# A change to a kernel

A Trainium2 kernel in raw Bass. Each change is traced through the code before it is run; then its result is given, and at the end why.

## The kernel

This version passes the check below.

~~~python
import concourse.bass as bass
from concourse import mybir
from contextlib import ExitStack
def xattn_ffn_kernel(nc, x, ctx_in, w_q, w_qk, w_kv, w_v, route_w, a_w, b_w, out):
    f32, f16 = mybir.dt.float32, mybir.dt.float16
    ALU, ACT, AX = mybir.AluOpType, mybir.ActivationFunctionType, mybir.AxisListType
    NB, P, E = x.shape
    LQ = w_q.shape[1]
    L = w_kv.shape[1]
    H = w_qk.shape[1] // L
    HD = w_v.shape[1] // H
    NX, R, _ = a_w.shape
    ER = NX * R
    HR = ER + NX
    C = E // P
    HC = C // 2
    BANK = 512
    G4 = 4
    NG = H // G4
    OB = BANK // (HD + 1)
    OM = H - 2 * OB
    EPS = 1e-5
    WS = 16.0
    KS = 32.0
    BS = 64.0
    MS = 64.0
    SOFT = 1.0 / (WS * L ** 0.5)
    FS = 1.0 / (WS * BS)
    WARM = 36
    RING = 4
    FIRST, LAST, LOOP = -1, NB + 1, (4, NB - 4)
    with ExitStack() as stack:
        def sb(name, shape, dt):
            return stack.enter_context(nc.sbuf_tensor(name, shape, dt))
        def pb(name, shape):
            return stack.enter_context(nc.psum_tensor(name, shape, f32))
        def sem(name):
            return stack.enter_context(nc.semaphore(name))
        wq = sb("wq", [P, C, LQ], f32)
        wkv_f = sb("wkv_f", [P, C, L], f32)
        wkv_hi = sb("wkv_hi", [P, C, L], f16)
        wkv_lo = sb("wkv_lo", [P, C, L], f16)
        wqk_f = sb("wqk_f", [P, C, 2, L], f32)
        wqk_hi = sb("wqk_hi", [P, C, 2 * L], f16)
        wqk_lo = sb("wqk_lo", [P, C, 2 * L], f16)
        wv_f = sb("wv_f", [P, E], f32)
        wv_hi = sb("wv_hi", [P, E], f16)
        wv_st = sb("wv_st", [P, E], f16)
        a_f = sb("a_f", [P, E], f32)
        r_f = sb("r_f", [NX, E], f32)
        ar = sb("ar", [P, C, HR], f32)
        b_f = sb("b_f", [P, NX, C, R], f32)
        b_p = sb("b_p", [P, C, NX, R], f32)
        b_hi = sb("b_hi", [P, E], f16)
        b_lo = sb("b_lo", [P, E], f16)
        ident = sb("ident", [P, P], f32)
        pick = sb("pick", [H, H, P], f16)
        prefer = sb("prefer", [P, NX], f32)
        mhalf = sb("mhalf", [P, 1], f32)
        x_sb = sb("x_sb", [P, RING, E], f32)
        c_sb = sb("c_sb", [P, RING, E], f32)
        xn = sb("xn", [P, 2, E], f32)
        xT = sb("xT", [P, C, P], f32)
        c_hi = sb("c_hi", [P, C, P], f16)
        c_lo = sb("c_lo", [P, C, P], f16)
        k_f = sb("k_f", [P, 2, L], f32)
        q_hi = sb("q_hi", [P, P], f16)
        q_lo = sb("q_lo", [P, P], f16)
        k_hi = sb("k_hi", [P, 2, P], f16)
        k_lo = sb("k_lo", [P, 2, P], f16)
        g_hi = sb("g_hi", [P, 2, C, P], f16)
        g_lo = sb("g_lo", [P, 2, C, P], f16)
        v_hi = sb("v_hi", [P, 2, H, HD + 1], f16)
        v_lo = sb("v_lo", [P, 2, H, HD + 1], f16)
        nmax = sb("nmax", [P, H], f32)
        nmaxT = sb("nmaxT", [H, P], f16)
        prob = sb("prob", [P, NG, BANK], f32)
        p_hi = sb("p_hi", [P, NG, BANK], f16)
        p_lo = sb("p_lo", [P, NG, BANK], f16)
        rsum = sb("rsum", [P, H], f32)
        o_sb = sb("o_sb", [P, 2, E], f32)
        y_sb = sb("y_sb", [P, RING, E], f32)
        yn = sb("yn", [P, 2, E], f32)
        yT = sb("yT", [P, C, P], f32)
        h_sb = sb("h_sb", [P, HR], f32)
        top = sb("top", [P, 4], f32)
        tie = sb("tie", [P, NX], f32)
        rw = sb("rw", [P, NX], f32)
        wh = sb("wh", [P, NX, R], f32)
        w_hi = sb("w_hi", [P, P], f16)
        w_lo = sb("w_lo", [P, P], f16)
        o_out = sb("o_out", [P, 2, E], f32)
        bn = sb("bn", [P, 2, 2, 6], f32)
        mv = sb("mv", [P, 2, 2, 2], f32)
        ln = sb("ln", [P, 2, 3], f32)
        T = pb("T", [P, 2, BANK])
        S = pb("S", [P, BANK])
        D = pb("D", [P, 2, BANK])
        O = pb("O", [P, 2, BANK])
        M = pb("M", [P, BANK])
        x_in = [sem(f"x_in{n}") for n in range(RING)]
        c_in = [sem(f"c_in{n}") for n in range(RING)]
        wq_in, wkv_in, wqk_in, wv_in, a_in, b_in = (sem(n) for n in (
            "wq_in", "wkv_in", "wqk_in", "wv_in", "a_in", "b_in"))
        consts, apart = sem("consts"), sem("apart")
        wqk_ready, wvh_ready, wv_ready = sem("wqk_ready"), sem("wvh_ready"), sem("wv_ready")
        a_tr, a_ready, r_tr, r_ready = sem("a_tr"), sem("a_ready"), sem("r_tr"), sem("r_ready")
        b_scaled, b_tr, bhi_ready, b_ready = sem("b_scaled"), sem("b_tr"), sem("bhi_ready"), sem("b_ready")
        x_bn2, y_bn2, x_stat, y_stat = sem("x_bn2"), sem("y_bn2"), sem("x_stat"), sem("y_stat")
        x_ln, y_ln = sem("x_ln"), sem("y_ln")
        xn_ready, yn_ready, y_ready2 = sem("xn_ready"), sem("yn_ready"), sem("y_ready2")
        xT_mm2, xT_ready2 = sem("xT_mm2"), sem("xT_ready2")
        cT_mm2, chi_ready2, clo_ready2 = sem("cT_mm2"), sem("chi_ready2"), sem("clo_ready2")
        wkv_ready, k_mm, k_ready = sem("wkv_ready"), sem("k_mm"), sem("k_ready")
        yT_mm2, yT0_ready, yT1_ready = sem("yT_mm2"), sem("yT0_ready"), sem("yT1_ready")
        q_mm, qhi_ready, qlo_ready = sem("q_mm"), sem("qhi_ready"), sem("qlo_ready")
        kT_mm, khi_ready, klo_ready = sem("kT_mm"), sem("khi_ready"), sem("klo_ready")
        g_mm2, ghi_ready2, glo_ready2 = sem("g_mm2"), sem("ghi_ready2"), sem("glo_ready2")
        v_mm2, vhi_ready2, vlo_ready2 = sem("v_mm2"), sem("vhi_ready2"), sem("vlo_ready2")
        s_mm4, max_ready4 = sem("s_mm4"), sem("max_ready4")
        nT_mm, nT_ready = sem("nT_mm"), sem("nT_ready")
        d_mm4, phi_ready4, exp_ready4, plo_ready4 = sem("d_mm4"), sem("phi_ready4"), sem("exp_ready4"), sem("plo_ready4")
        pv_mm4, om_ready, o_ready = sem("pv_mm4"), sem("om_ready"), sem("o_ready")
        h_mm, h_ready, wh_ready = sem("h_mm"), sem("h_ready"), sem("wh_ready")
        wT_mm, whi_ready, wlo_ready = sem("wT_mm"), sem("whi_ready"), sem("wlo_ready")
        f_mm2, out_ready2 = sem("f_mm2"), sem("out_ready2")
        stored = [sem(f"stored{n}") for n in range(2)]
        o_step2, route4, pool_chain = sem("o_step2"), sem("route4"), sem("pool_chain")
        def live(b):
            return not isinstance(b, int) or 0 <= b < NB
        def at(i, n):
            return isinstance(i, int) and i == n
        def wait(eng, s, n):
            if not isinstance(n, int) or n > 0:
                eng.wait_ge(s, n)
        def wait_apart(eng, s, n):
            wait(eng, s, n)
            eng.sem_inc(apart, 1)
        def arrived(eng, s, b, m, ring):
            eng.wait_ge(s[m], (16 // ring) * (b - m) + 16)
        def in_chunks(bank):
            return bank.rearrange("p (c t) -> p c t", t=P)
        def b_chunks(b, k):
            return b[:].rearrange("p (t c) -> p c t", c=C)[:, k * HC:(k + 1) * HC, :]
        def pipeline(eng, iteration, first=FIRST, loop=LOOP, last=LAST):
            for i in range(first, loop[0]):
                iteration(i, i % RING)
            with eng.Fori(loop[0], loop[1] - RING + 1, RING) as i0:
                for n in range(RING):
                    iteration(i0 + n, (loop[0] + n) % RING)
            for i in range(loop[1], last + 1):
                iteration(i, i % RING)
        block = stack.enter_context(nc.Block())
        @block.sync
        def _(sp):
            def load(b, m):
                sp.dma_start(x_sb[:, m, :], x[b, :, :]).then_inc(x_in[m], 16)
                sp.dma_start(c_sb[:, m, :], ctx_in[b, :, :]).then_inc(c_in[m], 16)
            load(0, 0)
            sp.dma_start(wq[:], w_q.rearrange("(c p) n -> p c n", p=P)).then_inc(wq_in, 16)
            sp.dma_start(wkv_f[:], w_kv.rearrange("(c p) n -> p c n", p=P)).then_inc(wkv_in, 16)
            qk = w_qk.rearrange("p (t c l) -> p t c l", t=2, l=L)
            for t in range(2):
                sp.dma_start(wqk_f[:, :, t, :], qk[:, t, :, :]).then_inc(wqk_in, 16)
            sp.dma_start(x_sb[:, 1, :], x[1, :, :]).then_inc(x_in[1], 16)
            for t in range(2):
                sp.dma_start(wv_f[t * L:(t + 1) * L, :], w_v).then_inc(wv_in, 16)
            sp.dma_start(c_sb[:, 1, :], ctx_in[1, :, :]).then_inc(c_in[1], 16)
            sp.dma_start(a_f[:], a_w.rearrange("e r d -> (e r) d")).then_inc(a_in, 16)
            sp.dma_start(r_f[:], route_w).then_inc(a_in, 16)
            sp.dma_start(b_f[:], b_w.rearrange("e (p c) r -> p e c r", p=P)).then_inc(b_in, 16)
            load(2, 2)
            def iteration(i, m):
                b = i + 3
                if live(b):
                    wait(sp, y_stat, i)
                    load(b, (m + 3) % RING)
                b = i - 2
                if live(b):
                    sp.wait_ge(out_ready2, 2 * b + 2)
                    sp.dma_start(out[b, :, :], o_out[:, m % 2, :]).then_inc(stored[m % 2], 16)
            pipeline(sp, iteration, first=0, loop=(2, 10))
            for n in range(2):
                sp.wait_ge(stored[n], 16 * (NB // 2))
        @block.gpsimd
        def _(pool):
            chain = [0]
            def link(ins):
                chain[0] += 1
                ins.then_inc(pool_chain, 1)
                pool.wait_ge(pool_chain, chain[0])
            link(nc.gpsimd.memset(ident[:], 0.0))
            nc.gpsimd.affine_select(out=ident[:], in_=ident[:], compare_op=ALU.not_equal, fill=1.0, base=0,
                                    pattern=[[-1, P]], channel_multiplier=1).then_inc(consts, 1)
            link(nc.gpsimd.memset(mhalf[:], -0.5))
            link(nc.gpsimd.memset(pick[:], 0.0))
            nc.gpsimd.affine_select(out=pick[:], in_=pick[:], compare_op=ALU.not_equal, fill=MS, base=0,
                                    pattern=[[-1, H], [0, P]], channel_multiplier=1).then_inc(consts, 1)
            for e in range(NX):
                nc.gpsimd.memset(prefer[:, e:e + 1], float(NX - e)).then_inc(consts, 1)
            nc.gpsimd.memset(v_hi[:, :, :, HD:HD + 1], WS).then_inc(consts, 1)
            nc.gpsimd.memset(v_lo[:, :, :, HD:HD + 1], 0.0).then_inc(consts, 1)
            def normalise(dst, src, stat, which, b, ln_step, done):
                wait_apart(pool, done, b)
                part = ln[:, which, :]
                nc.gpsimd.tensor_scalar(part[:, 1:2], stat[:, 1:2], 1.0, EPS, ALU.mult, ALU.add).then_inc(ln_step, 1)
                nc.gpsimd.tensor_scalar(part[:, 0:1], stat[:, 0:1], -1.0, 0.0, ALU.mult, ALU.add).then_inc(ln_step, 1)
                wait_apart(pool, ln_step, 3 * b + 1)
                nc.gpsimd.tensor_tensor(part[:, 2:3], part[:, 1:2], mhalf[:], ALU.pow).then_inc(ln_step, 1)
                wait_apart(pool, ln_step, 3 * b + 3)
                nc.gpsimd.tensor_scalar(dst, src, part[:, 0:1], part[:, 2:3], ALU.add, ALU.mult).then_inc(done, 1)
            def iteration(i, m):
                def low(g):
                    pool.wait_ge(exp_ready4, NG * i + g + 1)
                    wait(pool, pv_mm4, NG * (i - 1) + g + 1)
                    nc.gpsimd.tensor_tensor(p_lo[:, g, :], prob[:, g, :], p_hi[:, g, :],
                                            ALU.subtract).then_inc(plo_ready4, 1)
                if live(i):
                    low(0)
                b = i - 1
                if live(b):
                    pool.wait_ge(o_ready, b + 1)
                    wait(pool, out_ready2, 2 * (b - 1))
                    for k in range(2):
                        half = slice(k * BANK, (k + 1) * BANK)
                        nc.gpsimd.tensor_tensor(y_sb[:, (m - 1) % RING, half], x_sb[:, (m - 1) % RING, half],
                                                o_sb[:, (m - 1) % 2, half], ALU.add).then_inc(y_ready2, 1)
                if live(i):
                    low(1)
                if live(b):
                    pool.wait_ge(y_stat, b + 1)
                    wait(pool, yT_mm2, 2 * (b - 1))
                    normalise(yn[:, (m - 1) % 2, :], y_sb[:, (m - 1) % RING, :], mv[:, 1, (m - 1) % 2, :],
                              1, b, y_ln, yn_ready)
                if live(i):
                    low(2)
                b = i + 2
                if live(b):
                    pool.wait_ge(x_stat, b + 1)
                    wait(pool, xT_mm2, 2 * (b - 1))
                    normalise(xn[:, m % 2, :], x_sb[:, (m + 2) % RING, :], mv[:, 0, m % 2, :],
                              0, b, x_ln, xn_ready)
                if live(i):
                    low(3)
                if at(i, FIRST):
                    wait_apart(pool, b_in, 16)
                    nc.gpsimd.tensor_scalar(b_p[:].rearrange("p c e r -> p e c r"), b_f[:], BS, 0.0,
                                            ALU.mult, ALU.add).then_inc(b_scaled, 1)
            pipeline(pool, iteration, first=FIRST - 1)
        @block.vector
        def _(dve):
            def half_statistics(src, which, b, k, step, done):
                if k == 0:
                    wait(dve, done, b)
                nc.vector.bn_stats(bn[:, which, k, :], src[:, k * BANK:(k + 1) * BANK]).then_inc(step, 1)
            def statistics(which, b, slot, step, done):
                wait_apart(dve, step, 2 * b + 2)
                nc.vector.bn_aggr(mv[:, which, slot, :], bn[:, which, :, :]).then_inc(done, 1)
            def iteration(i, m):
                def maximum(g):
                    dve.wait_ge(s_mm4, NG * (i + 1) + g + 1)
                    h0 = C * (g % 2) + G4 * (g // 2)
                    nc.vector.tensor_reduce(nmax[:, h0:h0 + G4], S[:].rearrange("p (h t) -> p h t", t=P),
                                            AX.X, ALU.max, negate=True).then_inc(max_ready4, 1)
                b = i - 1
                if live(b):
                    dve.wait_ge(pv_mm4, NG * b + NG)
                    wait(dve, y_ready2, 2 * (b - 1))
                    om = S[:, 0:OM * (HD + 1)].rearrange("p (h d) -> p h d", h=OM)
                    oe = O[:, :, 0:OB * (HD + 1)].rearrange("p k (h d) -> p k h d", h=OB)
                    slot = o_sb[:, (m - 1) % 2, :]
                    nc.vector.reciprocal(rsum[:, 2 * OB:H], om[:, :, HD]).then_inc(o_step2, 1)
                    re = rsum[:, 0:2 * OB].rearrange("p (k h) -> p k h", k=2)
                    nc.vector.reciprocal(re, oe[:, :, :, HD]).then_inc(o_step2, 1)
                    dve.wait_ge(o_step2, 2 * b + 2)
                    nc.vector.tensor_tensor(
                        slot[:, 2 * OB * HD:E].rearrange("p (h d) -> p h d", h=OM), om[:, :, 0:HD],
                        rsum[:, 2 * OB:H].unsqueeze(2).broadcast_to([P, OM, HD]), ALU.mult).then_inc(om_ready, 1)
                    nc.vector.tensor_tensor(
                        slot[:, 0:2 * OB * HD].rearrange("p (k h d) -> p k h d", k=2, h=OB), oe[:, :, :, 0:HD],
                        re.unsqueeze(3).broadcast_to([P, 2, OB, HD]), ALU.mult).then_inc(o_ready, 1)
                b = i - 2
                if live(b):
                    dve.wait_ge(whi_ready, b + 1)
                    wait(dve, f_mm2, 2 * b)
                    nc.vector.scalar_tensor_tensor(w_lo[:], M[:, 0:P], WS, w_hi[:], ALU.mult,
                                                   ALU.subtract).then_inc(wlo_ready, 1)
                if at(i, FIRST):
                    dve.wait_ge(wkv_in, 16)
                    dve.wait_ge(wkv_ready, 1)
                    nc.vector.scalar_tensor_tensor(wkv_lo[:], wkv_f[:], KS, wkv_hi[:],
                                                   ALU.mult, ALU.subtract).then_inc(wkv_ready, 1)
                    dve.wait_ge(wqk_in, 32)
                    dve.wait_ge(wqk_ready, 1)
                    nc.vector.scalar_tensor_tensor(wqk_lo[:], wqk_f[:].rearrange("p c t l -> p c (t l)"), WS,
                                                   wqk_hi[:], ALU.mult, ALU.subtract).then_inc(wqk_ready, 1)
                def x_statistics(b):
                    arrived(dve, x_in, b, (m + 2) % RING, RING)
                    wait(dve, xn_ready, b - 1)
                    for k in range(2):
                        half_statistics(x_sb[:, (m + 2) % RING, :], 0, b, k, x_bn2, x_stat)
                    statistics(0, b, m % 2, x_bn2, x_stat)
                if live(i + 2) and not at(i, FIRST):
                    x_statistics(i + 2)
                b = i - 1
                if live(b):
                    dve.wait_ge(y_ready2, 2 * b + 1)
                    half_statistics(y_sb[:, (m - 1) % RING, :], 1, b, 0, y_bn2, y_stat)
                b, s = i + 1, (m + 1) % 2
                if live(b):
                    wait(dve, k_mm, b)
                    for k in range(2):
                        dve.wait_ge(chi_ready2, 2 * b + k + 1)
                        nc.vector.tensor_tensor(c_lo[:, k * HC:(k + 1) * HC, :], T[:, k, :].rearrange(
                            "p (j t) -> p j t", t=P), c_hi[:, k * HC:(k + 1) * HC, :],
                            ALU.subtract).then_inc(clo_ready2, 1)
                    dve.wait_ge(qhi_ready, b + 1)
                    wait(dve, g_mm2, 2 * b)
                    nc.vector.tensor_tensor(q_lo[:], M[:, 0:P], q_hi[:], ALU.subtract).then_inc(qlo_ready, 1)
                if at(i, FIRST):
                    x_statistics(i + 2)
                b = i - 1
                if live(b):
                    dve.wait_ge(y_ready2, 2 * b + 2)
                    half_statistics(y_sb[:, (m - 1) % RING, :], 1, b, 1, y_bn2, y_stat)
                    wait(dve, yn_ready, b - 1)
                    statistics(1, b, (m - 1) % 2, y_bn2, y_stat)
                b = i + 1
                if live(b):
                    wait(dve, d_mm4, NG * (b - 1))
                    for k in range(2):
                        dve.wait_ge(ghi_ready2, 2 * b + k + 1)
                        nc.vector.tensor_tensor(g_lo[:, s, k * HC:(k + 1) * HC, :], T[:, k, :].rearrange(
                            "p (j t) -> p j t", t=P), g_hi[:, s, k * HC:(k + 1) * HC, :],
                            ALU.subtract).then_inc(glo_ready2, 1)
                    dve.wait_ge(khi_ready, b + 1)
                    nc.vector.tensor_tensor(k_lo[:, s, :], M[:, 0:P], k_hi[:, s, :],
                                            ALU.subtract).then_inc(klo_ready, 1)
                if at(i, FIRST):
                    dve.wait_ge(wv_in, 32)
                    dve.wait_ge(wvh_ready, 1)
                    nc.vector.scalar_tensor_tensor(wv_st[L:P, :], wv_f[L:P, :], WS, wv_hi[L:P, :],
                                                   ALU.mult, ALU.subtract).then_inc(wv_ready, 1)
                if live(i + 1):
                    wait(dve, nT_mm, i + 1)
                    maximum(0)
                b = i - 1
                if live(b):
                    dve.wait_ge(yT_mm2, 2 * b + 2)
                    wait(dve, h_mm, b)
                    nc.vector.tensor_copy(yT[:, HC:C, :], T[:, 1, :].rearrange(
                        "p (j t) -> p j t", t=P)).then_inc(yT1_ready, 1)
                b = i + 1
                if live(b):
                    maximum(1)
                    maximum(2)
                    wait(dve, pv_mm4, NG * (b - 1))
                    for k in range(2):
                        dve.wait_ge(vhi_ready2, 2 * b + k + 1)
                        hs = slice(k * (H // 2), (k + 1) * (H // 2))
                        nc.vector.tensor_tensor(v_lo[:, s, hs, 0:HD], T[:, k, :].rearrange(
                            "p (h d) -> p h d", d=HD), v_hi[:, s, hs, 0:HD], ALU.subtract).then_inc(vlo_ready2, 1)
                    maximum(3)
                b = i - 1
                if live(b):
                    dve.wait_ge(h_ready, b + 1)
                    wait(dve, wT_mm, b)
                    logits = h_sb[:, ER:HR]
                    nc.vector.tensor_reduce(top[:, 0:1], logits, AX.X, ALU.max).then_inc(route4, 1)
                    dve.wait_ge(route4, 4 * b + 1)
                    nc.vector.scalar_tensor_tensor(tie[:], logits, top[:, 0:1], prefer[:], ALU.is_equal,
                                                   ALU.mult).then_inc(route4, 1)
                    dve.wait_ge(route4, 4 * b + 2)
                    nc.vector.tensor_reduce(top[:, 1:2], tie[:], AX.X, ALU.max).then_inc(route4, 1)
                    dve.wait_ge(route4, 4 * b + 3)
                    nc.vector.tensor_scalar(rw[:], tie[:], top[:, 1:2], top[:, 0:1], ALU.is_equal,
                                            ALU.mult).then_inc(route4, 1)
                    dve.wait_ge(route4, 4 * b + 4)
                    nc.vector.tensor_tensor(wh[:], h_sb[:, 0:ER].rearrange("p (e r) -> p e r", e=NX),
                                            rw[:].unsqueeze(2).broadcast_to([P, NX, R]),
                                            ALU.mult).then_inc(wh_ready, 1)
                b = i - 2
                if live(b):
                    wait(dve, stored[m % 2], 8 * (b - m % 2))
                    for k in range(2):
                        dve.wait_ge(f_mm2, 2 * b + k + 1)
                        half = slice(k * BANK, (k + 1) * BANK)
                        nc.vector.scalar_tensor_tensor(o_out[:, m % 2, half], T[:, k, :], FS,
                                                       y_sb[:, (m - 2) % RING, half], ALU.mult,
                                                       ALU.add).then_inc(out_ready2, 1)
                if at(i, FIRST):
                    for k in range(2):
                        dve.wait_ge(bhi_ready, k + 1)
                        nc.vector.tensor_tensor(b_chunks(b_lo, k), in_chunks(O[:, k, :]), b_chunks(b_hi, k),
                                                ALU.subtract).then_inc(b_ready, 1)
            dve.wait_ge(consts, 1 + 1 + NX + 2)
            pipeline(dve, iteration, first=FIRST - 1)
        @block.scalar
        def _(act):
            act.wait_ge(wkv_in, 16)
            nc.scalar.activation(wkv_hi[:], wkv_f[:], ACT.Copy, scale=KS).then_inc(wkv_ready, 1)
            def copy_out(dst, mm, free, free_n, done, b):
                wait(act, free, free_n)
                for k in range(2):
                    act.wait_ge(mm, 2 * b + k + 1)
                    nc.scalar.activation(dst[:, k * HC:(k + 1) * HC, :], T[:, k, :].rearrange(
                        "p (j t) -> p j t", t=P), ACT.Copy).then_inc(done, 1)
            def exps(b, g, between=None):
                act.wait_ge(d_mm4, NG * b + g + 1)
                wait(act, pv_mm4, NG * (b - 1) + g + 1)
                nc.scalar.activation(p_hi[:, g, :], D[:, g % 2, :], ACT.Exp, scale=SOFT).then_inc(phi_ready4, 1)
                if between:
                    between()
                nc.scalar.activation(prob[:, g, :], D[:, g % 2, :], ACT.Exp, scale=SOFT).then_inc(exp_ready4, 1)
            def iteration(i, m):
                s = (m + 1) % 2
                b = i - 2
                if live(b):
                    act.wait_ge(wT_mm, b + 1)
                    wait(act, f_mm2, 2 * b)
                    nc.scalar.activation(w_hi[:], M[:, 0:P], ACT.Copy, scale=WS).then_inc(whi_ready, 1)
                if live(i + 1):
                    copy_out(xT, xT_mm2, q_mm, i + 1, xT_ready2, i + 1)
                if at(i, FIRST):
                    act.wait_ge(wqk_in, 32)
                    nc.scalar.activation(wqk_hi[:], wqk_f[:].rearrange("p c t l -> p c (t l)"), ACT.Copy,
                                         scale=WS).then_inc(wqk_ready, 1)
                if live(i):
                    exps(i, 1)
                b = i + 1
                if live(b):
                    copy_out(c_hi, cT_mm2, k_mm, b, chi_ready2, b)
                    act.wait_ge(q_mm, b + 1)
                    wait(act, g_mm2, 2 * b)
                    nc.scalar.activation(q_hi[:], M[:, 0:P], ACT.Copy).then_inc(qhi_ready, 1)
                if live(i):
                    exps(i, 2)
                if live(b):
                    act.wait_ge(k_mm, b + 1)
                    wait(act, kT_mm, b)
                    nc.scalar.activation(k_f[:], M[:, 0:L].unsqueeze(1).broadcast_to([P, 2, L]), ACT.Copy,
                                         scale=1.0 / KS).then_inc(k_ready, 1)
                    wait(act, d_mm4, NG * (b - 1))
                    wait(act, v_mm2, 2 * (b - 1))
                    for k in range(2):
                        act.wait_ge(g_mm2, 2 * b + k + 1)
                        nc.scalar.activation(g_hi[:, s, k * HC:(k + 1) * HC, :], T[:, k, :].rearrange(
                            "p (j t) -> p j t", t=P), ACT.Copy).then_inc(ghi_ready2, 1)
                    act.wait_ge(kT_mm, b + 1)
                    nc.scalar.activation(k_hi[:, s, :], M[:, 0:P], ACT.Copy).then_inc(khi_ready, 1)
                if at(i, FIRST):
                    act.wait_ge(wv_in, 32)
                    nc.scalar.activation(wv_hi[L:P, :], wv_f[L:P, :], ACT.Copy, scale=WS).then_inc(wvh_ready, 1)
                    nc.scalar.activation(wv_st[0:L, :], wv_f[0:L, :], ACT.Copy, scale=WS).then_inc(wv_ready, 1)
                    for k in range(2):
                        act.wait_ge(a_tr, k + 1)
                        nc.scalar.activation(ar[:, k * HC:(k + 1) * HC, 0:ER], in_chunks(D[:, k, :]),
                                             ACT.Copy).then_inc(a_ready, 1)
                def copy_yT0():
                    act.wait_ge(yT_mm2, 2 * i - 1)
                    wait(act, h_mm, i - 1)
                    nc.scalar.activation(yT[:, 0:HC, :], T[:, 0, :].rearrange(
                        "p (j t) -> p j t", t=P), ACT.Copy).then_inc(yT0_ready, 1)
                if live(i):
                    exps(i, 3, copy_yT0 if live(i - 1) else None)
                elif live(i - 1):
                    copy_yT0()
                if live(b):
                    wait(act, pv_mm4, NG * (b - 1))
                    for k in range(2):
                        act.wait_ge(v_mm2, 2 * b + k + 1)
                        nc.scalar.activation(v_hi[:, s, k * (H // 2):(k + 1) * (H // 2), 0:HD], T[:, k, :].rearrange(
                            "p (h d) -> p h d", d=HD), ACT.Copy).then_inc(vhi_ready2, 1)
                if live(i - 1):
                    act.wait_ge(h_mm, i)
                    wait(act, wh_ready, i - 1)
                    nc.scalar.activation(h_sb[:], M[:, 0:HR], ACT.Copy).then_inc(h_ready, 1)
                if at(i, FIRST):
                    act.wait_ge(r_tr, 1)
                    nc.scalar.activation(ar[:, :, ER:HR], O[:, 0, 0:C * NX].rearrange("p (c e) -> p c e", e=NX),
                                         ACT.Copy).then_inc(r_ready, 1)
                    for k in range(2):
                        act.wait_ge(b_tr, k + 1)
                        nc.scalar.activation(b_chunks(b_hi, k), in_chunks(O[:, k, :]),
                                             ACT.Copy).then_inc(bhi_ready, 1)
                if live(b):
                    act.wait_ge(nT_mm, b + 1)
                    wait(act, d_mm4, NG * b)
                    nc.scalar.activation(nmaxT[:], M[0:H, 0:P], ACT.Copy, scale=1.0 / MS).then_inc(nT_ready, 1)
                if live(b):
                    exps(b, 0)
            pipeline(act, iteration)
        @block.tensor
        def _(pe):
            def transposes(chunk, mm, free=None, banks=T):
                for c in range(C):
                    if c % HC == 0 and free:
                        free(c // HC)
                    last = nc.tensor.transpose(banks[:, c // HC, (c % HC) * P:(c % HC + 1) * P], chunk(c), ident[:])
                    if c % HC == HC - 1:
                        last.then_inc(mm, 1)
            def chunks_of(src):
                return lambda c: src[:, c * P:(c + 1) * P]
            def scores(b, m, g):
                if at(b, 0) and g == 0:
                    pe.wait_ge(a_ready, 2)
                if g == 0:
                    pe.wait_ge(klo_ready, b + 1)
                    pe.wait_ge(glo_ready2, 2 * b + 2)
                wait(pe, exp_ready4, NG * b + g - 1)
                s, j0 = m % 2, G4 * (g // 2)
                rows = slice(L * (g % 2), L * (g % 2 + 1))
                d = D[:, g % 2, :]
                hi = g_hi[rows, s, j0:j0 + G4, :].rearrange("p j t -> p (j t)")
                lo = g_lo[rows, s, j0:j0 + G4, :].rearrange("p j t -> p (j t)")
                nc.tensor.matmul(d, k_hi[rows, s, :], hi, start=True, stop=False)
                nc.tensor.matmul(d, k_hi[rows, s, :], lo, start=False, stop=False)
                nc.tensor.matmul(d, k_lo[rows, s, :], hi, start=False, stop=False)
                if g == 0:
                    pe.wait_ge(nT_ready, b + 1)
                for n in range(G4):
                    last = nc.tensor.matmul(d[:, n * P:(n + 1) * P], pick[:, C * (g % 2) + j0 + n, :], nmaxT[:],
                                            start=False, stop=(n == G4 - 1))
                last.then_inc(d_mm4, 1)
            def outputs(b, m, g):
                if at(b, 0) and g == 0:
                    pe.wait_ge(b_ready, 2)
                if g == 0:
                    pe.wait_ge(vlo_ready2, 2 * b + 2)
                    wait(pe, o_ready, b)
                if g == NG - 1 and live(b + 1):
                    pe.wait_ge(max_ready4, NG * (b + 1) + NG)
                pe.wait_ge(plo_ready4, NG * b + g + 1)
                for n in range(G4):
                    h = C * (g % 2) + G4 * (g // 2) + n
                    bank = S if h >= 2 * OB else O[:, h // OB, :]
                    col = (h % OB) * (HD + 1)
                    o = bank[:, col:col + HD + 1]
                    hi, lo = p_hi[:, g, n * P:(n + 1) * P], p_lo[:, g, n * P:(n + 1) * P]
                    nc.tensor.matmul(o, hi, v_hi[:, m % 2, h, :], start=True, stop=False)
                    nc.tensor.matmul(o, hi, v_lo[:, m % 2, h, :], start=False, stop=False)
                    last = nc.tensor.matmul(o, lo, v_hi[:, m % 2, h, :], start=False, stop=True)
                last.then_inc(pv_mm4, 1)
            def maxima(b, m, g):
                if g == 0:
                    pe.wait_ge(khi_ready, b + 1)
                    pe.wait_ge(ghi_ready2, 2 * b + 2)
                wait(pe, max_ready4, NG * b + g)
                if g == 0:
                    wait(pe, om_ready, b - 1)
                rows = slice(L * (g % 2), L * (g % 2 + 1))
                for n in range(G4):
                    last = nc.tensor.matmul(S[:, n * P:(n + 1) * P], g_hi[rows, m % 2, G4 * (g // 2) + n, :],
                                            k_hi[rows, m % 2, :], start=True, stop=True)
                last.then_inc(s_mm4, 1)
            def experts(b, k):
                pe.wait_ge(yT1_ready if k else yT0_ready, b + 1)
                for c in range(k * HC, (k + 1) * HC):
                    last = nc.tensor.matmul(M[:, 0:HR], yT[:, c, :], ar[:, c, :], start=(c == 0), stop=(c == C - 1))
                if k == 1:
                    last.then_inc(h_mm, 1)
            def iteration(i, m):
                n1, n1s = i + 1, (m + 1) % 2
                b = i - 2
                if live(b):
                    pe.wait_ge(wh_ready, b + 1)
                    if live(i):
                        pe.wait_ge(nT_ready, i + 1)
                    else:
                        wait(pe, h_ready, min(i - 1, NB))
                    nc.tensor.transpose(M[:, 0:P], wh[:].rearrange("p e r -> p (e r)"), ident[:]).then_inc(wT_mm, 1)
                if live(n1):
                    pe.wait_ge(xn_ready, n1 + 1)
                    def free(k):
                        wait(pe, vlo_ready2, 2 * i + k + 1)
                        if not isinstance(i, int) or i >= 3:
                            pe.wait_ge(out_ready2, 2 * (i - 3) + k + 1)
                    transposes(chunks_of(xn[:, n1s, :]), xT_mm2, None if at(i, FIRST) else free)
                if live(i):
                    scores(i, m, 1)
                if live(n1):
                    arrived(pe, c_in, n1, (m + 1) % RING, RING)
                    transposes(chunks_of(c_sb[:, (m + 1) % RING, :]), cT_mm2,
                               lambda k: pe.wait_ge(xT_ready2, 2 * n1 + k + 1))
                    if live(i - 2):
                        pe.wait_ge(wlo_ready, i - 1)
                    else:
                        wait(pe, nT_ready, n1)
                    if at(i, FIRST):
                        pe.wait_ge(wq_in, 16)
                    for c in range(C):
                        last = nc.tensor.matmul(M[:, 0:P], wq[:, c, :], xT[:, c, :], start=(c == 0), stop=(c == C - 1))
                    last.then_inc(q_mm, 1)
                if live(i):
                    outputs(i, m, 0)
                    scores(i, m, 2)
                if live(n1):
                    pe.wait_ge(clo_ready2, 2 * n1 + 2)
                    if at(i, FIRST):
                        pe.wait_ge(wkv_ready, 2)
                    pe.wait_ge(qlo_ready, n1 + 1)
                    for c in range(C):
                        k = M[:, 0:L]
                        nc.tensor.matmul(k, c_hi[:, c, :], wkv_hi[:, c, :], start=(c == 0), stop=False)
                        nc.tensor.matmul(k, c_hi[:, c, :], wkv_lo[:, c, :], start=False, stop=False)
                        last = nc.tensor.matmul(k, c_lo[:, c, :], wkv_hi[:, c, :], start=False, stop=(c == C - 1))
                    last.then_inc(k_mm, 1)
                    if at(i, FIRST):
                        pe.wait_ge(wqk_ready, 2)
                    for j in range(C):
                        g = T[:, j // HC, (j % HC) * P:(j % HC + 1) * P]
                        nc.tensor.matmul(g, wqk_hi[:, j, :], q_hi[:], start=True, stop=False)
                        nc.tensor.matmul(g, wqk_hi[:, j, :], q_lo[:], start=False, stop=False)
                        last = nc.tensor.matmul(g, wqk_lo[:, j, :], q_hi[:], start=False, stop=True)
                        if j % HC == HC - 1:
                            last.then_inc(g_mm2, 1)
                    pe.wait_ge(k_ready, n1 + 1)
                    nc.tensor.transpose(M[:, 0:P], k_f[:].rearrange("p t l -> p (t l)"), ident[:]).then_inc(kT_mm, 1)
                if live(i):
                    outputs(i, m, 1)
                    scores(i, m, 3)
                if live(n1):
                    maxima(n1, m + 1, 0)
                if at(i, FIRST):
                    pe.wait_ge(a_in, 32)
                    transposes(chunks_of(a_f), a_tr, banks=D)
                if live(i - 1):
                    pe.wait_ge(yn_ready, i)
                    def free(k):
                        if live(n1):
                            pe.wait_ge(glo_ready2, 2 * n1 + k + 1)
                        else:
                            pe.wait_ge(out_ready2, 2 * (i - 3) + k + 1)
                    transposes(chunks_of(yn[:, n1s, :]), yT_mm2, free)
                if live(n1):
                    maxima(n1, m + 1, 1)
                if at(i, FIRST):
                    for c in range(C):
                        last = nc.tensor.transpose(O[:, 0, c * NX:(c + 1) * NX], r_f[:, c * P:(c + 1) * P],
                                                   ident[0:NX, 0:NX])
                    last.then_inc(r_tr, 1)
                if live(i):
                    outputs(i, m, 2)
                if live(i - 1):
                    if live(n1):
                        pe.wait_ge(klo_ready, n1 + 1)
                    else:
                        pe.wait_ge(wlo_ready, i - 1)
                    if at(i, 1):
                        pe.wait_ge(r_ready, 1)
                    experts(i - 1, 0)
                if live(n1):
                    maxima(n1, m + 1, 2)
                    pe.wait_ge(klo_ready, n1 + 1)
                    if at(i, FIRST):
                        pe.wait_ge(wv_ready, 2)
                    for k in range(2):
                        if live(i - 1):
                            pe.wait_ge(yT1_ready if k else yT0_ready, i)
                        else:
                            pe.wait_ge(glo_ready2, 2 * n1 + k + 1)
                        half = slice(k * BANK, (k + 1) * BANK)
                        nc.tensor.matmul(T[:, k, :], k_hi[:, n1s, :], wv_st[:, half], start=True, stop=False)
                        nc.tensor.matmul(T[:, k, :], k_lo[:, n1s, :], wv_st[:, half], start=False,
                                         stop=True).then_inc(v_mm2, 1)
                if live(n1):
                    maxima(n1, m + 1, 3)
                if at(i, FIRST):
                    pe.wait_ge(b_scaled, 1)
                    pe.wait_ge(r_ready, 1)
                    transposes(lambda c: b_p[:, c, :, :].rearrange("p e r -> p (e r)"), b_tr, banks=O)
                if live(i - 1):
                    experts(i - 1, 1)
                def ffn(k):
                    if live(n1):
                        pe.wait_ge(vlo_ready2, 2 * n1 + k + 1)
                    elif live(i - 1):
                        pe.wait_ge(yT1_ready if k else yT0_ready, i)
                    else:
                        pe.wait_ge(out_ready2, 2 * (i - 3) + k + 1)
                    half = slice(k * BANK, (k + 1) * BANK)
                    nc.tensor.matmul(T[:, k, :], w_hi[:], b_hi[:, half], start=True, stop=False)
                    nc.tensor.matmul(T[:, k, :], w_hi[:], b_lo[:, half], start=False, stop=False)
                    nc.tensor.matmul(T[:, k, :], w_lo[:], b_hi[:, half], start=False, stop=True).then_inc(f_mm2, 1)
                if live(i - 2):
                    pe.wait_ge(wlo_ready, i - 1)
                    ffn(0)
                    ffn(1)
                if live(i):
                    outputs(i, m, 3)
                if live(n1):
                    pe.wait_ge(max_ready4, NG * n1 + NG)
                    if live(i - 1):
                        pe.wait_ge(h_ready, i)
                    else:
                        pe.wait_ge(klo_ready, n1 + 1)
                    nc.tensor.transpose(M[0:H, 0:P], nmax[:], ident[:]).then_inc(nT_mm, 1)
                if live(n1):
                    scores(n1, m + 1, 0)
            pe.wait_ge(consts, 1)
            for n in range(WARM):
                nc.tensor.transpose(O[:, 0, 0:P], ident[:], ident[:])
            pe.wait_ge(consts, 1 + 1 + NX + 2)
            pipeline(pe, iteration)
_INS = ['x', 'ctx_4096', 'L0_xattn_Wq_d', 'L0_xattn_W_qk', 'L0_xattn_Wkv_d', 'L0_xattn_Wv_u',
        'L0_ffn_route_w', 'L0_ffn_A', 'L0_ffn_Bw']
_OUTS = [((16, 128, 1024), 'float32')]
def kernel(**inputs):
    import numpy as _np
    import concourse.bacc as _bacc
    from concourse import mybir as _mybir
    from concourse.bass_utils import run_bass_kernel_spmd as _run
    nc = _bacc.Bacc("TRN2", target_bir_lowering=False, num_devices=1)
    arrays, args = {}, []
    for name in _INS:
        a = _np.ascontiguousarray(inputs[name])
        arrays[f"in_{name}_dram"] = a
        args.append(nc.dram_tensor(f"in_{name}_dram", a.shape, _mybir.dt.from_np(a.dtype), kind="ExternalInput").ap())
    for i, (shape, dtype) in enumerate(_OUTS):
        dt = _mybir.dt.from_np(_np.dtype(dtype))
        args.append(nc.dram_tensor(f"out_{i}_dram", shape, dt, kind="ExternalOutput").ap())
    xattn_ffn_kernel(nc, *args)
    r = _run(nc, [arrays], core_ids=[0])
    return r.results[0]["out_0_dram"]
~~~

## The check

Each version is built for the chip and then run in the instruction-level simulator with its race detector on. The run must end, and the outputs must be finite and agree with the reference within bounds. A version can fail by a data race, a semaphore race, a deadlock, NaN or inf, wrong values, a read of memory that it has not written, or a refusal by the build. The simulator fills memory that was never written with NaN and refuses most reads of bytes that still belong to an earlier tile.

## Change 1, to the kernel above

~~~diff
--- before.py
+++ after.py
@@ -215,24 +215,25 @@
                     wait(pool, pv_mm4, NG * (i - 1) + g + 1)
                     nc.gpsimd.tensor_tensor(p_lo[:, g, :], prob[:, g, :], p_hi[:, g, :],
                                             ALU.subtract).then_inc(plo_ready4, 1)
-                if live(i):
+                low_here = live(i) and not at(i, NB - 1)
+                if low_here:
                     low(0)
                 b = i - 1
-                if live(b):
+                if live(b) and not at(i, NB):
                     pool.wait_ge(o_ready, b + 1)
-                    wait(pool, out_ready2, 2 * (b - 1))
+                    wait(pool, out_ready2, 2 * (b - 2))
                     for k in range(2):
                         half = slice(k * BANK, (k + 1) * BANK)
                         nc.gpsimd.tensor_tensor(y_sb[:, (m - 1) % RING, half], x_sb[:, (m - 1) % RING, half],
                                                 o_sb[:, (m - 1) % 2, half], ALU.add).then_inc(y_ready2, 1)
-                if live(i):
+                if low_here:
                     low(1)
                 if live(b):
                     pool.wait_ge(y_stat, b + 1)
                     wait(pool, yT_mm2, 2 * (b - 1))
                     normalise(yn[:, (m - 1) % 2, :], y_sb[:, (m - 1) % RING, :], mv[:, 1, (m - 1) % 2, :],
                               1, b, y_ln, yn_ready)
-                if live(i):
+                if low_here:
                     low(2)
                 b = i + 2
                 if live(b):
@@ -240,7 +241,7 @@
                     wait(pool, xT_mm2, 2 * (b - 1))
                     normalise(xn[:, m % 2, :], x_sb[:, (m + 2) % RING, :], mv[:, 0, m % 2, :],
                               0, b, x_ln, xn_ready)
-                if live(i):
+                if low_here:
                     low(3)
                 if at(i, FIRST):
                     wait_apart(pool, b_in, 16)
@@ -262,13 +263,17 @@
                     h0 = C * (g % 2) + G4 * (g // 2)
                     nc.vector.tensor_reduce(nmax[:, h0:h0 + G4], S[:].rearrange("p (h t) -> p h t", t=P),
                                             AX.X, ALU.max, negate=True).then_inc(max_ready4, 1)
-                b = i - 1
-                if live(b):
+                def low(g):
+                    dve.wait_ge(exp_ready4, NG * i + g + 1)
+                    wait(dve, pv_mm4, NG * (i - 1) + g + 1)
+                    nc.vector.tensor_tensor(p_lo[:, g, :], prob[:, g, :], p_hi[:, g, :],
+                                            ALU.subtract).then_inc(plo_ready4, 1)
+                def attention_output(b, n):
                     dve.wait_ge(pv_mm4, NG * b + NG)
                     wait(dve, y_ready2, 2 * (b - 1))
                     om = S[:, 0:OM * (HD + 1)].rearrange("p (h d) -> p h d", h=OM)
                     oe = O[:, :, 0:OB * (HD + 1)].rearrange("p k (h d) -> p k h d", h=OB)
-                    slot = o_sb[:, (m - 1) % 2, :]
+                    slot = o_sb[:, n % 2, :]
                     nc.vector.reciprocal(rsum[:, 2 * OB:H], om[:, :, HD]).then_inc(o_step2, 1)
                     re = rsum[:, 0:2 * OB].rearrange("p (k h) -> p k h", k=2)
                     nc.vector.reciprocal(re, oe[:, :, :, HD]).then_inc(o_step2, 1)
@@ -279,6 +284,17 @@
                     nc.vector.tensor_tensor(
                         slot[:, 0:2 * OB * HD].rearrange("p (k h d) -> p k h d", k=2, h=OB), oe[:, :, :, 0:HD],
                         re.unsqueeze(3).broadcast_to([P, 2, OB, HD]), ALU.mult).then_inc(o_ready, 1)
+                def y_half(b, n, k):
+                    dve.wait_ge(y_ready2, 2 * b + k + 1)
+                    half_statistics(y_sb[:, n % RING, :], 1, b, k, y_bn2, y_stat)
+                def y_both(b, n):
+                    wait(dve, yn_ready, b - 1)
+                    statistics(1, b, n % 2, y_bn2, y_stat)
+                if live(i - 1) and not at(i, NB):
+                    attention_output(i - 1, m - 1)
+                if at(i, NB - 1):
+                    low(0)
+                    low(1)
                 b = i - 2
                 if live(b):
                     dve.wait_ge(whi_ready, b + 1)
@@ -302,10 +318,10 @@
                     statistics(0, b, m % 2, x_bn2, x_stat)
                 if live(i + 2) and not at(i, FIRST):
                     x_statistics(i + 2)
-                b = i - 1
-                if live(b):
-                    dve.wait_ge(y_ready2, 2 * b + 1)
-                    half_statistics(y_sb[:, (m - 1) % RING, :], 1, b, 0, y_bn2, y_stat)
+                if live(i - 1) and not at(i, NB):
+                    y_half(i - 1, m - 1, 0)
+                if at(i, NB - 1):
+                    low(2)
                 b, s = i + 1, (m + 1) % 2
                 if live(b):
                     wait(dve, k_mm, b)
@@ -319,12 +335,17 @@
                     nc.vector.tensor_tensor(q_lo[:], M[:, 0:P], q_hi[:], ALU.subtract).then_inc(qlo_ready, 1)
                 if at(i, FIRST):
                     x_statistics(i + 2)
-                b = i - 1
-                if live(b):
-                    dve.wait_ge(y_ready2, 2 * b + 2)
-                    half_statistics(y_sb[:, (m - 1) % RING, :], 1, b, 1, y_bn2, y_stat)
-                    wait(dve, yn_ready, b - 1)
-                    statistics(1, b, (m - 1) % 2, y_bn2, y_stat)
+                if live(i - 1) and not at(i, NB):
+                    y_half(i - 1, m - 1, 1)
+                    y_both(i - 1, m - 1)
+                if at(i, NB - 1):
+                    low(3)
+                    attention_output(i, m)
+                    dve.wait_ge(o_ready, i + 1)
+                    for k in range(2):
+                        half = slice(k * BANK, (k + 1) * BANK)
+                        nc.vector.tensor_tensor(y_sb[:, m, half], x_sb[:, m, half], o_sb[:, m % 2, half],
+                                                ALU.add).then_inc(y_ready2, 1)
                 b = i + 1
                 if live(b):
                     wait(dve, d_mm4, NG * (b - 1))
@@ -341,6 +362,10 @@
                     dve.wait_ge(wvh_ready, 1)
                     nc.vector.scalar_tensor_tensor(wv_st[L:P, :], wv_f[L:P, :], WS, wv_hi[L:P, :],
                                                    ALU.mult, ALU.subtract).then_inc(wv_ready, 1)
+                if at(i, NB - 1):
+                    y_half(i, m, 0)
+                    y_half(i, m, 1)
+                    y_both(i, m)
                 if live(i + 1):
                     wait(dve, nT_mm, i + 1)
                     maximum(0)
@@ -631,6 +656,9 @@
                             pe.wait_ge(glo_ready2, 2 * n1 + k + 1)
                         else:
                             pe.wait_ge(out_ready2, 2 * (i - 3) + k + 1)
+                    if at(i, NB - 1):
+                        outputs(i, m, 2)
+                        outputs(i, m, 3)
                     transposes(chunks_of(yn[:, n1s, :]), yT_mm2, free)
                 if live(n1):
                     maxima(n1, m + 1, 1)
@@ -639,7 +667,7 @@
                         last = nc.tensor.transpose(O[:, 0, c * NX:(c + 1) * NX], r_f[:, c * P:(c + 1) * P],
                                                    ident[0:NX, 0:NX])
                     last.then_inc(r_tr, 1)
-                if live(i):
+                if live(i) and not at(i, NB - 1):
                     outputs(i, m, 2)
                 if live(i - 1):
                     if live(n1):
@@ -686,7 +714,7 @@
                     pe.wait_ge(wlo_ready, i - 1)
                     ffn(0)
                     ffn(1)
-                if live(i):
+                if live(i) and not at(i, NB - 1):
                     outputs(i, m, 3)
                 if live(n1):
                     pe.wait_ge(max_ready4, NG * n1 + NG)
~~~

### Trace

1. Hunks in order.
 - Pool: `low_here` drops all four `low(g)` at i = NB-1. The y addition is skipped at i = NB, and its wait becomes `2 * (b - 2)`. Touches p_lo, plo_ready4, y_sb, y_ready2, out_ready2.
 - DVE: new `low(g)`; the attention block becomes `attention_output(b, n)`; new helpers `y_half` and `y_both`; at i = NB-1, `low(0)` and `low(1)` follow the attention output.
 - DVE: the first y half is skipped at i = NB; `low(2)` is added at NB-1.
 - DVE: the second y half is skipped at NB; at NB-1 come `low(3)`, `attention_output(i, m)` and the y additions. Touches S, O, o_sb, x_sb, y_sb, o_ready, y_ready2.
 - DVE: y statistics of block 15 move into i = 15. Touches bn, mv, y_bn2, y_stat.
 - PE: at NB-1, `outputs(i, m, 2)` and `outputs(i, m, 3)` move before the yn transposes; their two old places are skipped then. Touches S, O, T, pv_mm4, yT_mm2.
 - The scalar block has no hunk.

2. Sizes. x is 16x128x1024, so NB = 16. E = 1024 and P = 128 give C = 8. The Fori covers i = 4..11, and i = 12..17 are unrolled with integer i. `at(i, NB - 1)` is thus true exactly at i = 15, where m = 3. NG = 4 follows from H = 16 (two groups of 8 heads, as `C * (g % 2)` indexes them) and G4 = 4.

3. Does the looser `wait(pool, out_ready2, 2 * (b - 2))` let Pool overwrite y_sb too early? Slot b % 4 was last used by block b-4, and its final reader is the DVE `o_out` operation, which increments out_ready2. All reads of block b-4 are done at count 2(b-3). For b = 4 the wait is 4 and 2 is needed; for b = 8 it is 12 and 10 is needed; for b = 14 it is 24 and 22 is needed. One block of slack remains, so the slot is free.

4. Two engines now increment plo_ready4. Can a PE wait be met by the wrong one? Pool makes 60 increments, through block 14. DVE's `low(0)` for block 15 comes after `attention_output(14, ...)`, whose `dve.wait_ge(pv_mm4, NG * b + NG)` is 60. PE reaches pv_mm4 = 60 only after `pe.wait_ge(plo_ready4, NG * b + g + 1)` passed at 60. All Pool increments therefore precede DVE's first, and values 61..64 belong to DVE alone.

5. The same question for y_ready2. Pool reaches 30 with block 14. DVE increments for block 15 only after `y_half(14, 2, 1)`, which waits for 2*14 + 2 = 30. The order holds.

6. Operands of the new DVE lows: p_lo, prob and p_hi are SBUF tensors starting at partition 0, so their starting quadrant is the same, as the Trainium skill's VectorE page advises for two SBUF inputs. The write is into SBUF, so the PSUM word rule does not apply. prob and p_hi of group g are written by ACT before exp_ready4 counts, both on ACT's strict FIFO, and PE's earlier reads of p_lo are covered by the pv_mm4 wait.

7. Iteration 15, all engines, beginning with the first groups.
 - DVE: `attention_output(14, 2)` needs pv_mm4 = 60, supplied at PE's iteration 14; o_ready becomes 15.
 - DVE `low(0)` needs exp_ready4 >= 61, from ACT's `exps(15, 0)` at the end of ACT's iteration 14. plo_ready4 becomes 61.
 - PE: the w transpose of block 13 needs wh_ready 14 and nT_ready 16, both from iteration 14. `scores(15, 3, 1)` needs exp_ready4 >= 60; d_mm4 becomes 62.
 - ACT: w_hi of block 13, then `exps(15, 1)`; exp_ready4 becomes 62. DVE `low(1)` passes; plo_ready4 is 62.
 - PE: `outputs(15, 3, 0)` needs plo 61 and o_ready 15; `scores(15, 3, 2)` needs exp_ready4 61; d_mm4 becomes 63.
 - ACT: `exps(15, 2)`; exp_ready4 becomes 63.

8. Middle part of the same iteration.
 - DVE: w_lo of block 13 after whi_ready 14. `y_half(14, 2, 0)` needs y_ready2 29; Pool's addition needs o_ready 15 and out_ready2 24, both available. `low(2)` needs exp_ready4 63; plo_ready4 becomes 63. Then `y_half(14, 2, 1)` and `y_both`, so y_stat becomes 15.
 - Pool: yn of block 14 is normalised; yn_ready becomes 15.
 - PE: `outputs(15, 3, 1)` with plo 62, `scores(15, 3, 3)` with exp_ready4 >= 62; d_mm4 becomes 64. `pe.wait_ge(yn_ready, i)` passes at 15.
 No engine is stuck up to here.

9. What does group 3 need? DVE's next operation is `low(3)`: `dve.wait_ge(exp_ready4, NG * i + g + 1)` = 64. That increment comes from the second activation in `exps(15, 3, ...)`. The untouched ACT line is `exps(i, 3, copy_yT0 if live(i - 1) else None)`. live(14) is true, so `between` is `copy_yT0`, called after p_hi is written and before prob is written with `.then_inc(exp_ready4, 1)`.

10. `copy_yT0` begins `act.wait_ge(yT_mm2, 2 * i - 1)` = 29. Blocks 0..13 supplied 28, so 29 is the first half of block 14's yn transposes. In PE's stream those are `transposes(chunks_of(yn[:, n1s, :]), yT_mm2, free)` in iteration 15, and the diff puts `outputs(i, m, 2)` and `outputs(i, m, 3)` directly before them.

11. `outputs(15, 3, 2)` needs plo 63, which exists. `outputs(15, 3, 3)` has `pe.wait_ge(plo_ready4, NG * b + g + 1)` = 64; the `max_ready4` wait is skipped because live(16) is false. plo 64 is `low(3)` on DVE, the only remaining producer since Pool's lows are off at i = 15.

12. Closing the ring: PE holds at plo_ready4 >= 64, before the transposes; DVE holds at exp_ready4 >= 64 in `low(3)`; ACT holds at yT_mm2 >= 29 inside `exps(15, 3)`; yT_mm2 stays at 28 because PE is behind its own wait. Each stream executes its waits in order, and nothing else increments these three semaphores. In the earlier order, the transposes preceded `outputs(i, m, 3)`, so ACT could go on. Timing does not matter: the ring forms on every schedule.

13. Remaining places, briefly. DVE's `attention_output(15, 3)`, the y additions and the moved statistics all stand after `low(3)`, so they are never reached. Pool at i = 16 would wait for y_stat 16, which also never comes. These stalls follow from the ring.

14. Weighing: the shared semaphores and the looser y_sb wait are ordered. No race precedes iteration 15. The certain fault is the three-engine cycle PE, DVE, ACT in iteration 15, so the run is expected never to end.

Verdict before the run: it deadlocks (chance of passing: 2 in 100).

### Result

The version deadlocked.

~~~text
DeadlockException: Deadlock detected!
simulate(): machine quiescent with 40 timeline(s) still parked — deadlock:
  core 0 I-1777: parked on SemWait { wait: SyncWait { sync_type: semaphore, id: 165, ant_name: Some("exp_ready4"), wait_mode: sem_ge_imm, wait_value: Some(64), wait_reg: None }, receive_overhead_ns: 11 }
  core 0 I-183: parked on SemWait { wait: SyncWait { sync_type: semaphore, id: 177, ant_name: Some("out_ready2"), wait_mode: sem_ge_imm, wait_value: Some(28), wait_reg: None }, receive_overhead_ns: 0 }
  core 0 I-2625: parked on SemWait { wait: SyncWait { sync_type: semaphore, id: 144, ant_name: Some("yT_mm2"), wait_mode: sem_ge_imm, wait_value: Some(29), wait_reg: None }, receive_overhead_ns: 4 }
  core 0 I-5648: parked on SemWait { wait: SyncWait { sync_type: semaphore, id: 166, ant_name: Some("plo_ready4"), wait_mode: sem_ge_imm, wait_value: Some(64), wait_reg: None }, receive_overhead_ns: 29 }
~~~

## Trying a fix

Step 12 names this ring: the parked `exp_ready4` 64 is DVE's `low(3)`, `plo_ready4` 64 is PE's `outputs(15, 3, 3)`, and `yT_mm2` 29 is ACT's `copy_yT0` between the two exponentials. ACT must run the copy after `exp_ready4` 64; the early outputs then stay in place.

~~~diff
--- before.py
+++ after.py
@@ -488,6 +488,6 @@
                         "p (j t) -> p j t", t=P), ACT.Copy).then_inc(yT0_ready, 1)
                 if live(i):
-                    exps(i, 3, copy_yT0 if live(i - 1) else None)
-                elif live(i - 1):
+                    exps(i, 3, copy_yT0 if live(i - 1) and not at(i, NB - 1) else None)
+                if live(i - 1) and (not live(i) or at(i, NB - 1)):
                     copy_yT0()
                 if live(b):
~~~

At i = 15 `exps(15, 3)` needs only `d_mm4` 64, so `low(3)`, the early outputs and the yn transposes follow in turn. `copy_yT0` still runs once per block. The first fault may hide one in the DVE tail, but `attention_output(15, 3)` finds `pv_mm4` 64 without later work, `y_ready2` reaches 32, and Pool's last normalisation finds `y_stat` 16. The slots of o_sb, mv and yn are guarded, so a pass is likely. Chance of passing: 90 in 100.

The patched version passed the check.

The pass confirms, in the simulator (the patched version was not run on a chip), that the patch cures the ring. It gives up copying between the group 3 exponentials at i = 15. "needs only `d_mm4` 64" is false: `exps` also waits for `pv_mm4` 60, already supplied. "ACT must" is false too: by the code, PE could run the transposes before `outputs(i, m, 3)`, giving up part of the move. No hunk was tested alone.

## Why change 1 failed

The rule that decides the case comes from the code: an engine takes its waits in order, so a cycle of waits whose missing increments each stand behind another wait of the cycle never opens. In the first passing kernel the transposes preceded `outputs(i, m, 3)`, so the callback in ACT found its increment. The Trainium skill's page on debugging hangs names unsatisfiable waits as a usual cause. A chip would hang too (not run).

The trace in hindsight. The forecast of the verdict was right, and by the true cause. Steps 9 to 12 decided it, and they hold: the callback between the two activations, the count of 28 against 29, and the ring. The count of 28 comes from the code, not from the message. Step 2's Fori range is too wide a claim: the sync block has `loop=(2, 10)` and covers i = 2..9, but it calls no `at`, so the verdict is untouched. Step 2 derives NG = 4 from index expressions because the weight shapes are not printed; the printed 64 = 4 * 15 + 4 agrees with it. Step 13 rightly names its stalls as consequences; the store of block 13, which waits for out_ready2 at 2 * 13 + 2 = 28, is one more. The pass of the patched version supports, in the simulator, the closed doubts of steps 3 to 6.

To carry over. When a change moves one engine's work ahead of another piece in its stream, check the waits that stand ahead of each producer it depends on, in that producer's own stream, and so on back through the producers of those waits, for an increment that the move has put behind it. Here the wait sat in a callback between two activations, two engines back.
